# Rescheduling the shared-expert work under the routing phase, with earlier weight and gather prefetch, a four-slot final load ring and some work moved to GpSimd

A Trainium2 kernel in raw Bass, reviewed for correctness before it was run.

## The reference

~~~python
import numpy as np
import jax
import jax.numpy as jnp
def _softmax(x, axis=-1):
    return jax.nn.softmax(x, axis=axis)
def _gelu(x):
    return jax.nn.gelu(x, approximate=True)
def _silu(x):
    return jax.nn.silu(x)
def _sigmoid(x):
    return jax.nn.sigmoid(x)
def _layernorm(x, axis=-1, eps=1e-05):
    m = jnp.mean(x, axis=axis, keepdims=True)
    v = jnp.var(x, axis=axis, keepdims=True)
    return (x - m) / jnp.sqrt(v + eps)
def _scatter_add(tgt, idx, src, axis=0):
    return tgt.at[idx].add(src)
def _segment_sum(src, seg, n):
    return jax.ops.segment_sum(src, seg, n)
kernel_name = 'mk_sandwich_d1_jaxref_r4_d6cbc8'
def setup_inputs(seed: int=0):
    np.random.seed(seed)
    _w = jnp.asarray
    def _L0_attn_setup():
        import jax, jax.numpy as jnp
        import numpy as np
        B, T, D, N, R = (2, 512, 256, 16, 64)
        key = jax.random.key(seed)
        ks = jax.random.split(key, 8)
        sc = 0.02
        return {'x': jax.random.normal(ks[0], (B, T, D), jnp.float32), 'W_in': jax.random.normal(ks[1], (2 * D, D), jnp.float32) * sc, 'conv_w': jax.random.normal(ks[2], (D, 3), jnp.float32) * sc, 'W_x': jax.random.normal(ks[3], (R + 2 * N, D), jnp.float32) * sc, 'W_dt': jax.random.normal(ks[4], (D, R), jnp.float32) * sc, 'b_dt': jnp.ones((D,), jnp.float32), 'A_log': jnp.full((D, N), -2.0, jnp.float32), 'D_param': jnp.ones((D,), jnp.float32), 'W_C': jax.random.normal(ks[5], (D, N), jnp.float32) * sc, 'W_out': jax.random.normal(ks[6], (D, D), jnp.float32) * sc}
    _L0_attn_in = _L0_attn_setup()
    def _L0_ffn_setup():
        import jax, jax.numpy as jnp
        import numpy as np
        TOP_K = 2
        key = jax.random.key(seed)
        ks = jax.random.split(key, 6)
        B, S, H, F, E = (4, 512, 256, 1024, 8)
        x = jax.random.normal(ks[0], (B, S, H), dtype=jnp.float32)
        gate_w = jax.random.normal(ks[1], (E, H), dtype=jnp.float32) * 0.02
        W1 = jax.random.normal(ks[2], (E, H, F), dtype=jnp.float32) * (1.0 / np.sqrt(H))
        b1 = jnp.zeros((E, F), dtype=jnp.float32)
        W2 = jax.random.normal(ks[3], (E, F, H), dtype=jnp.float32) * (1.0 / np.sqrt(F))
        b2 = jnp.zeros((E, H), dtype=jnp.float32)
        sW1 = jax.random.normal(ks[4], (H, F), dtype=jnp.float32) * (1.0 / np.sqrt(H))
        sb1 = jnp.zeros((F,), dtype=jnp.float32)
        sW2 = jax.random.normal(ks[5], (F, H), dtype=jnp.float32) * (1.0 / np.sqrt(F))
        sb2 = jnp.zeros((H,), dtype=jnp.float32)
        return {'x': x, 'gate_w': gate_w, 'W1': W1, 'b1': b1, 'W2': W2, 'b2': b2, 'sW1': sW1, 'sb1': sb1, 'sW2': sW2, 'sb2': sb2}
    _L0_ffn_in = _L0_ffn_setup()
    _d = {'L0_attn_x': _L0_attn_in['x'], 'L0_attn_W_in': _L0_attn_in['W_in'], 'L0_attn_conv_w': _L0_attn_in['conv_w'], 'L0_attn_W_x': _L0_attn_in['W_x'], 'L0_attn_W_dt': _L0_attn_in['W_dt'], 'L0_attn_b_dt': _L0_attn_in['b_dt'], 'L0_attn_A_log': _L0_attn_in['A_log'], 'L0_attn_D_param': _L0_attn_in['D_param'], 'L0_attn_W_C': _L0_attn_in['W_C'], 'L0_attn_W_out': _L0_attn_in['W_out'], 'L0_ffn_gate_w': _L0_ffn_in['gate_w'], 'L0_ffn_W1': _L0_ffn_in['W1'], 'L0_ffn_b1': _L0_ffn_in['b1'], 'L0_ffn_W2': _L0_ffn_in['W2'], 'L0_ffn_b2': _L0_ffn_in['b2'], 'L0_ffn_sW1': _L0_ffn_in['sW1'], 'L0_ffn_sb1': _L0_ffn_in['sb1'], 'L0_ffn_sW2': _L0_ffn_in['sW2'], 'L0_ffn_sb2': _L0_ffn_in['sb2']}
    _x0 = _d['L0_attn_x']
    _d['L0_attn_x'] = jax.random.normal(jax.random.fold_in(jax.random.key(seed), 1), (4, 1024, 256), dtype=_x0.dtype)
    del _x0
    return _d
def reference(L0_attn_x, L0_attn_W_in, L0_attn_conv_w, L0_attn_W_x, L0_attn_W_dt, L0_attn_b_dt, L0_attn_A_log, L0_attn_D_param, L0_attn_W_C, L0_attn_W_out, L0_ffn_gate_w, L0_ffn_W1, L0_ffn_b1, L0_ffn_W2, L0_ffn_b2, L0_ffn_sW1, L0_ffn_sb1, L0_ffn_sW2, L0_ffn_sb2):
    def _L0_attn_ref(x, W_in, conv_w, W_x, W_dt, b_dt, A_log, D_param, W_C, W_out):
        import jax, jax.numpy as jnp
        import numpy as np
        B, T, D, N, R = (2, 512, 256, 16, 64)
        xz = jnp.einsum('btd,ed->bte', x, W_in)
        xc, z = jnp.split(xz, 2, axis=-1)
        xp = jnp.pad(xc, ((0, 0), (1, 1), (0, 0)))
        xconv = xp[:, :-2] * conv_w[:, 0] + xp[:, 1:-1] * conv_w[:, 1] + xp[:, 2:] * conv_w[:, 2]
        xs = jax.nn.silu(xconv)
        x_dbl = jnp.einsum('btd,ed->bte', xs, W_x)
        dt_param = x_dbl[..., :R]
        Bp = x_dbl[..., R:R + N]
        Cp = x_dbl[..., R + N:]
        dt = jax.nn.softplus(dt_param @ W_dt.T + b_dt) + 1e-05
        A_disc = jnp.exp(-jnp.exp(A_log)[None, None] * dt[..., None])
        Bx = Bp[:, :, None, :] * dt[..., None] * xs[..., None]
        C = Cp @ W_C.T
        def step(s, inp):
            A_t, Bx_t = inp
            s = A_t * s + Bx_t
            return (s, s.sum(-1))
        s0 = jnp.zeros((x.shape[0], D, N), x.dtype)
        _, ssum = jax.lax.scan(step, s0, (A_disc.transpose(1, 0, 2, 3), Bx.transpose(1, 0, 2, 3)))
        ssum = ssum.transpose(1, 0, 2)
        y = C * ssum + D_param * xs
        return jnp.einsum('btd,ed->bte', y, W_out) * jax.nn.silu(z)
    def _L0_ffn_ref(x, gate_w, W1, b1, W2, b2, sW1, sb1, sW2, sb2):
        import jax, jax.numpy as jnp
        import numpy as np
        TOP_K = 2
        B, S, H = x.shape
        E = gate_w.shape[0]
        x_flat = x.reshape(-1, H)
        logits = x_flat @ gate_w.T
        probs = jax.nn.softmax(logits.astype(jnp.float32), axis=-1)
        top_w, sel = jax.lax.top_k(probs, TOP_K)
        top_w = top_w / jnp.sum(top_w, axis=-1, keepdims=True)
        combine = jnp.sum(jax.nn.one_hot(sel, E, dtype=top_w.dtype) * top_w[..., None], axis=1)
        combine = combine.astype(x.dtype)
        h = jax.nn.gelu(jnp.einsum('th,ehf->tef', x_flat, W1) + b1[None], approximate=False)
        y = jnp.einsum('tef,efh->teh', h, W2) + b2[None]
        out = jnp.einsum('teh,te->th', y, combine)
        sh = jax.nn.gelu(x_flat @ sW1 + sb1, approximate=False)
        out = out + sh @ sW2 + sb2
        return out.reshape(B, S, H)
    x = L0_attn_x
    x = x + _layernorm(_L0_attn_ref(_layernorm(x, axis=-1), L0_attn_W_in, L0_attn_conv_w, L0_attn_W_x, L0_attn_W_dt, L0_attn_b_dt, L0_attn_A_log, L0_attn_D_param, L0_attn_W_C, L0_attn_W_out), axis=-1)
    x = x + _layernorm(_L0_ffn_ref(_layernorm(x, axis=-1), L0_ffn_gate_w, L0_ffn_W1, L0_ffn_b1, L0_ffn_W2, L0_ffn_b2, L0_ffn_sW1, L0_ffn_sb1, L0_ffn_sW2, L0_ffn_sb2), axis=-1)
    return x
_drawn_inputs = setup_inputs
def setup_inputs(seed=0):
    import zlib
    import numpy as np
    out = dict(_drawn_inputs(seed))
    spreads = {'L0_attn_b_dt': (1.0, 0.6),
     'L0_attn_A_log': (-2.0, 0.6),
     'L0_attn_D_param': (1.0, 0.2),
     'L0_ffn_b1': (0.0, 0.1),
     'L0_ffn_b2': (0.0, 0.1),
     'L0_ffn_sb1': (0.0, 0.1),
     'L0_ffn_sb2': (0.0, 0.1)}
    factors = {'L0_attn_W_x': 50.436, 'L0_attn_W_dt': 64.0, 'L0_attn_W_C': 47.309}
    for name, (base, spread) in spreads.items():
        noise = np.random.default_rng([zlib.crc32(name.encode()), seed]).standard_normal(out[name].shape)
        drawn = base * np.exp(spread * noise) if base else spread * noise
        out[name] = jnp.asarray(drawn.astype(out[name].dtype))
    for name, factor in factors.items():
        out[name] = (out[name] * factor).astype(out[name].dtype)
    return out
~~~

## The kernel before

This version passed the check below.

Parts that the change does not touch are left out, as marked.

~~~python
import concourse.bass as bass
from concourse import mybir
from contextlib import ExitStack
T, D, F, E, NB, TB = 4096, 256, 1024, 8, 4, 1024
NTOK = T // 128
ROWS = 256
NTILE = (2 * T + E * (ROWS - 1)) // ROWS
NCOL = NTILE * ROWS // 128
CI, CT, CO, CM8, CTH, CTI, CMH, CEP, CP, CR, CV = 0, 128, 256, 384, 392, 408, 448, 456, 457, 458, 586
CW = 650
class Queues:
    ENGINES = ("tensor", "vector", "scalar", "gpsimd", "sync")
    def __init__(self, sem):
        self.items = {e: [] for e in self.ENGINES}
        self.sems = {e: sem("s_" + e) for e in self.ENGINES}
        self.count = {e: 0 for e in self.ENGINES}
    def op(self, engine, fn, *after):
        self.count[engine] += 1
        self.items[engine].append((fn, after, self.sems[engine], 1))
        return (self.sems[engine], self.count[engine], engine)
    def bare(self, engine, fn, *after):
        self.items[engine].append((fn, after, None, 0))
    def dma(self, engine, lane, fn, *after):
        lane.count += 16
        self.items[engine].append((fn, after, lane.sem, 16))
# ... lines 26 to 39 left out
class Ring:
    def __init__(self, bufs):
        self.bufs, self.free, self.at = bufs, [() for _ in bufs], -1
        self.held = set()
    def take(self):
        assert len(self.held) < len(self.bufs)
        self.at = (self.at + 1) % len(self.bufs)
# ... lines 47 to 53 left out
def build(nc, x, W_inT, conv_w, W_xT, W_dtT, b_dt, A_log, D_param, W_CT, W_outT, gate_wT,
          W1, b1, W2, b2, sW1, sb1, sW2, sb2, cst, sel, out):
    f32, bf16, i32, u32 = mybir.dt.float32, mybir.dt.bfloat16, mybir.dt.int32, mybir.dt.uint32
    ALU, ACT, AX = mybir.AluOpType, mybir.ActivationFunctionType, mybir.AxisListType
    x1_d = nc.dram_tensor("x1_d", [T, D], f32, kind="Internal").ap()
    xn_d = nc.dram_tensor("xn_d", [T, D], f32, kind="Internal").ap()
    sh_d = nc.dram_tensor("sh_d", [T, D], f32, kind="Internal").ap()
    z_d = nc.dram_tensor("z_d", [2 * T, D], f32, kind="Internal").ap()
    ctx = ExitStack()
    with ctx:
        def sb(name, shape, dt=f32):
            return ctx.enter_context(nc.sbuf_tensor(name, shape, dt))
        def sem(name):
            return ctx.enter_context(nc.semaphore(name))
# ... lines 68 to 74 left out
        C = sb("C", [128, CW])
        SEL = sb("SEL", [96, 16], bf16)
# ... lines 77 to 95 left out
        texp = sb("texp", [128, NTILE], i32)
        idg = sb("idg", [128, NCOL], i32)
        ids = sb("ids", [128, NCOL], i32)
        stats2 = [sb(f"stats{i}", [128, 8, 6]) for i in range(2)]
        mv2 = [sb(f"mv{i}", [128, 8, 2]) for i in range(2)]
        rs2 = [sb(f"rs{i}", [128, 8]) for i in range(2)]
        nm2 = [sb(f"nm{i}", [128, 8]) for i in range(2)]
        ARENA = 45060
        arena = sb("arena", [128, ARENA])
        at = [0]
        def cut(n):
            at[0] += n
            assert at[0] <= ARENA, at[0]
            return arena[:, at[0] - n:at[0]]
        PSUM = ctx.enter_context(nc.psum_tensor("psum", [128, 8 * 512], f32))
        PS = [PSUM[:, 512 * i:512 * i + 512] for i in range(8)]
        def load(dst, src, name="w"):
            return dma("sync", lane(name), lambda e: e.dma_start(dst, src))
        def rows8(a):
            return a.rearrange("(j p) d -> p j d", p=128)
        ringN = Ring([cut(2048).rearrange("p (c t) -> p c t", c=2) for _ in range(2)])
        hT = cut(2048).rearrange("p (f t) -> p f t", f=8)
        ringO = Ring([cut(512).rearrange("p (j d) -> p j d", j=2) for _ in range(2)])
        kept = at[0]
        ringX1 = Ring([cut(512).rearrange("p (j d) -> p j d", j=2) for _ in range(2)])
        TA = cut(2052)
        TBb = cut(2048)
# ... lines 123 to 131 left out
        bst = [cut(512).bitcast(bf16) for _ in range(2)]
        ringA = Ring([cut(1024) for _ in range(4)])
        ringS = Ring([cut(1024) for _ in range(7)])
        PA, PB = cut(2048), cut(2048)
        yb = PA.rearrange("p (c t) -> p c t", c=2)
        gb = nb = PB.rearrange("p (j d) -> p j d", j=8)
        gen = Ring(PS[4:8])
        bbr = Ring([PSUM[:, 0:1024], PSUM[:, 1024:2048]])
        st = {"ln": 0, ("ln", 0): (), ("ln", 1): (), "TA": (), "TB": (), "PA": (), "PB": (), "hT": (), "u": [(), ()]}
        R = {}
        x_t = {}
        def load_x(b):
            for h in range(4):
                x_t[b, h] = dma("sync", lane(f"x{h}"), lambda e, h=h: e.dma_start(
                    xnb[:, 2 * h:2 * h + 2, :], rows8(x[b])[:, 2 * h:2 * h + 2, :]), *st["TA"])
        load_x(0)
        load(C[:, :], cst)
        load(cw[:, :, :], conv_w.rearrange("(c p) k -> p c k", p=128))
        t_c = load(wxz[:, :, :], W_inT.rearrange("(c p) e -> p c e", p=128))
        z_wx = op("gpsimd", lambda e: e.memset(wx[:, :, :], 0.0))
        wxv = W_xT.rearrange("(c p) e -> p c e", p=128)
        pieces = [(0, 0, 64), (64, 80, 16)] + [(80 + 32 * g, 64, 16) for g in range(3)]
        for to, fr, n in pieces:
            t_wx = dma("sync", lane("wx"), lambda e, to=to, fr=fr, n=n: e.dma_start(
                wx[:, :, to:to + n], wxv[:, :, fr:fr + n]), z_wx)
        load(wdc[0:64, :], W_dtT, "v")
# ... lines 158 to 163 left out
        t_v = load(wg[:, :, :], gate_wT.rearrange("(c p) e -> p c e", p=128), "v")
        load(s1[:, :, :], sW1.rearrange("(c p) f -> p c f", p=128), "s")
        load(s2[:, :, :], sW2.rearrange("(c p) h -> p c h", p=128), "s")
        load(sb1t[:, :], sb1, "s")
        t_s = load(sb2t[:, :], sb2.unsqueeze(0).to_broadcast([128, D]), "s")
        def exp_ln():
            q.bare("scalar", lambda e: e.preload_act_table_set("natural_log_exp_and_others"))
        exp_ln()
        t_ea = op("scalar", lambda e: e.activation(nea[:, :, :], nea[:, :, :], ACT.Exp), t_v)
        t_nea = op("vector", lambda e: e.tensor_scalar(
            nea[:, :, :], nea[:, :, :], -1.0, None, ALU.mult), t_ea)
        def layernorm(src, dst, w, *ready, free=()):
            u = st["ln"] = (st["ln"] + 1) % 2
            stats, mv, rs, nm = stats2[u], mv2[u], rs2[u], nm2[u]
            for j in range(8):
                t = op("vector", lambda e, j=j: e.bn_stats(stats[:, j, :], src(j)), *ready[j])
            for j in range(8):
                t = op("vector", lambda e, j=j: e.bn_aggr(mv[:, j, :], stats[:, j, :]), t, *st["ln", u])
            t = op("vector", lambda e: e.tensor_scalar(rs[:, :], mv[:, :, 1], eps, None, ALU.add), t)
            t = op("gpsimd", lambda e: e.tensor_tensor(rs[:, :], rs[:, :], mhalf, ALU.pow), t)
            yield
            t = op("vector", lambda e: e.scalar_tensor_tensor(
                nm[:, :], mv[:, :, 0], -1.0, rs[:, :], ALU.mult, ALU.mult), t)
            for j in range(8):
                w.append(op("scalar", lambda e, j=j: e.activation(
                    dst(j), src(j), ACT.Identity, bias=nm[:, j:j + 1], scale=rs[:, j:j + 1]), t, *free))
            st["ln", u] = (w[-1],)
            yield
            yield
        def transposed(src, dst, after, free, w):
# ... lines 194 to 198 left out
            for h in range(2):
                w.append([])
                for c in range(2):
                    i, ps, fr = gen.take()
                    for j in range(4):
                        t = op("tensor", lambda e, j=j, c=c, h=h, ps=ps: e.transpose(
                            ps[:, 128 * j:128 * j + 128], src(4 * h + j)[:, 128 * c:128 * c + 128],
                            ident), t_c, after[4 * h + j], *fr)
# ... lines 207 to 212 left out
        def prep_a(b):
            r = R[b] = {"xt": [], "a": []}
            w, xt, a = [], r["xt"], r["a"]
            yield from layernorm(lambda j: xnb[:, j, :], lambda j: xnb[:, j, :], w,
                                 *[(x_t[b, j // 2], t_c) for j in range(8)])
            yield from transposed(lambda j: xnb[:, j, :], xnT, w, st["TB"], xt)
            a += [op("gpsimd", lambda e: e.memset(xcp[:, :, 0:1], 0.0), xt[1][1]),
                  op("gpsimd", lambda e: e.memset(xcp[:, :, 1025:1026], 0.0), xt[1][1])]
            for c in range(2):
                for h in range(2):
                    i, ps, fr = gen.take()
                    for k in range(2):
                        t = op("tensor", lambda e, c=c, h=h, k=k, ps=ps: e.matmul(
                            ps, wxz[:, k, 128 * c:128 * c + 128],
                            xnT[:, k, 512 * h:512 * h + 512], start=k == 0, stop=k == 1), *xt[h], *fr)
                    t = op("scalar", lambda e, c=c, h=h, ps=ps: e.copy(
                        xcp[:, c, 1 + 512 * h:513 + 512 * h], ps), t, xt[1][1])
                    gen.give(i, t)
                    a.append(t)
                    yield
        def prep_b(b):
            p, r = b % 2, R[b]
            xt, a = r["xt"], r["a"]
            cv, txs = [], []
            def conv(c):
                t = op("vector", lambda e: e.tensor_scalar(
                    xs[p][:, c, :], xcp[:, c, 1:1025], cw[:, c, 1:2], None, ALU.mult), *a, *st.get(f"xs{p}", ()))
                t = op("vector", lambda e: e.scalar_tensor_tensor(
                    xs[p][:, c, :], xcp[:, c, 0:1024], cw[:, c, 0:1], xs[p][:, c, :], ALU.mult, ALU.add), t)
                cv.append(op("vector", lambda e: e.scalar_tensor_tensor(
                    xs[p][:, c, :], xcp[:, c, 2:1026], cw[:, c, 2:3], xs[p][:, c, :], ALU.mult, ALU.add), t))
            def gate():
                for g in range(4):
                    i, ps, fr = gen.take()
                    for j in range(2):
                        for k in range(2):
                            t = op("tensor", lambda e, g=g, j=j, k=k, ps=ps: e.matmul(
                                ps[:, 256 * j:256 * j + 256], xnT[:, k, 128 * (2 * g + j):128 * (2 * g + j) + 128],
                                wxz[:, k, 256:512], start=k == 0, stop=k == 1), *xt[1], *fr)
                    z = op("scalar", lambda e, g=g, ps=ps: e.copy(
                        zsl[p][:, 2 * g:2 * g + 2, :], ps), t, *st.get(f"zs{p}", ()))
# ... lines 254 to 331 left out
        Y = []
# ... lines 333 to 354 left out
        AHEAD, YOUT = 3, 2
        def main(b):
# ... lines 357 to 377 left out
            for k in range(32):
# ... lines 379 to 386 left out
                t = op("vector", lambda e, bb=bb, c=c: e.tensor_tensor(
                    bb, us[:, c, :], bb, ALU.mult), t_b, r["u", c])
                st["u"][c] = (t,)
                i_s, S, fs = ringS.take()
                ia, A, t_a = a_of[k]
                t_sc = op("vector", lambda e, A=A, bb=bb, S=S: e.tensor_tensor_scan(
                    S, A, bb, 0.0, ALU.mult, ALU.add), t_a, t, *fs)
                ringA.give(ia, t_sc)
# ... lines 395 to 397 left out
                else:
                    t_p = op("gpsimd", lambda e, S=S, S0=S0: e.tensor_tensor(S0, S0, S, ALU.add), t_p, t_sc)
                    ringS.give(i_s, t_p)
                if n == 15:
# ... lines 402 to 407 left out
        def post(b):
            p, r = b % 2, R[b]
            gt = []
            def gated(g, i, ps, t):
                t = op("vector", lambda e: e.tensor_tensor(
                    gb[:, 2 * g:2 * g + 2, :], zsl[p][:, 2 * g:2 * g + 2, :],
                    ps.rearrange("p (j d) -> p j d", j=2), ALU.mult), t, r["zs"], *st["PB"])
                gen.give(i, t)
                gt.extend([t, t])
            held = None
            for g in range(4):
                i, ps, fr = gen.take()
                for j in range(2):
                    for k in range(2):
                        t = op("tensor", lambda e, g=g, j=j, k=k, ps=ps: e.matmul(
                            ps[:, 256 * j:256 * j + 256], yb[:, k, 128 * (2 * g + j):128 * (2 * g + j) + 128],
                            wout[:, k, :], start=k == 0, stop=k == 1), r["y"], *fr)
                st["PA"] = (t,)
                if held:
                    gated(*held)
                held = (g, i, ps, t)
                yield
            gated(*held)
            st[f"zs{p}"] = r["gated"] = (gt[-1],)
            w = []
            yield from layernorm(lambda j: gb[:, j, :], lambda j: gb[:, j, :], w, *[(t,) for t in gt])
            ta = []
            for h in range(4):
                sl = slice(2 * h, 2 * h + 2)
                ix, X1, fx = ringX1.take()
                t_x = dma("sync", lane(f"X{ix}"), lambda e, X1=X1, sl=sl: e.dma_start(
                    X1, rows8(x[b])[:, sl, :]), *fx)
                ta.append(op("gpsimd", lambda e, sl=sl, X1=X1: e.tensor_tensor(
                    gb[:, sl, :], X1, gb[:, sl, :], ALU.add), w[2 * h + 1], t_x))
                ringX1.give(ix, ta[-1])
            o1 = dma("sync", lane("x1"), lambda e: e.dma_start(
                rows8(x1_d[TB * b:TB * (b + 1), :]), gb), ta[3])
            yield
            w = []
            yield from layernorm(lambda j: gb[:, j, :], lambda j: nb[:, j, :], w,
                                 *[(ta[j // 2],) for j in range(8)], free=(o1,))
            o2 = dma("sync", lane("xn"), lambda e: e.dma_start(
                rows8(xn_d[TB * b:TB * (b + 1), :]), nb), w[7])
            r["stored"] = (o1, o2)
            xt = []
            i_n, nT, fn = ringN.take()
            yield from transposed(lambda j: nb[:, j, :], nT, w, fn, xt)
            r["nT"] = (i_n, nT, xt)
            st["PB"] = (o2, xt[1][1])
            i, ps, fr = gen.take()
            for j in range(8):
                for k in range(2):
                    t = op("tensor", lambda e, j=j, k=k, ps=ps: e.matmul(
                        ps[:, 8 * j:8 * j + 8], nT[:, k, 128 * j:128 * j + 128], wg[:, k, :],
                        start=k == 0, stop=k == 1), *xt[j // 4], *fr)
            t = op("scalar", lambda e, ps=ps: e.copy(
                lg[:, 8 * b:8 * b + 8, :], ps[:, 0:64].rearrange("p (j e) -> p j e", j=8)), t)
            gen.give(i, t)
            r["lg"] = t
            yield
        def shared(b, direct=False):
            r = R[b]
            i_n, nT, nts = r["nT"]
            for g in range(4):
                xt = nts[g // 2]
                hw = []
                def out(f, i, ps, t):
                    for a in range(2):
                        t = op("scalar", lambda e, a=a: e.activation(
                            hT[:, f + a, :], ps[:, 256 * a:256 * a + 256], ACT.Gelu if direct else ACT.Identity,
                            bias=sb1t[:, f + a:f + a + 1]), t, *st["hT"])
                        hw.append(t)
                    gen.give(i, t)
                held = None
                for f in range(0, 8, 2):
                    i, ps, fr = gen.take()
                    for a in range(2):
                        for k in range(2):
                            t = op("tensor", lambda e, f=f + a, a=a, k=k, g=g, ps=ps: e.matmul(
                                ps[:, 256 * a:256 * a + 256], s1[:, k, 128 * f:128 * f + 128],
                                nT[:, k, 256 * g:256 * g + 256], start=k == 0, stop=k == 1), t_s, *xt, *fr)
                    if g == 3 and f == 6:
                        ringN.give(i_n, t, r["lg"])
                    if held:
                        out(*held)
                    held = (f, i, ps, t)
                    yield
                out(*held)
                if not direct:
                    hw = [op("scalar", lambda e: e.activation(hT, hT, ACT.Gelu), hw[7])] * 8
                    exp_ln()
                    yield
                    yield
                i, ps, fr = gen.take()
                for j in range(2):
                    for f in range(8):
                        t = op("tensor", lambda e, j=j, f=f, ps=ps: e.matmul(
                            ps[:, 256 * j:256 * j + 256], hT[:, f, 128 * j:128 * j + 128], s2[:, f, :],
                            start=f == 0, stop=f == 7), hw[f], *fr)
                        if f % 4 == 3:
                            yield
                st["hT"] = (t,)
                io, O, fo = ringO.take()
                for j in range(2):
                    t2 = op("vector", lambda e, j=j, ps=ps, O=O: e.tensor_tensor(
                        O[:, j, :], sb2t[:, :], ps[:, 256 * j:256 * j + 256], ALU.add), t, t_s, *fo)
                gen.give(i, t2)
                o = dma("sync", lane(f"sh{io}"), lambda e, g=g, O=O: e.dma_start(
                    rows8(sh_d[TB * b + 256 * g:TB * b + 256 * g + 256, :]), O), t2)
                ringO.give(io, o)
                r.setdefault("sh", []).append(o)
        def chain(*gens):
            for g in gens:
                yield from g
        def part(side, n):
            for _ in range(n):
                next(side, None)
        def experts():
            for b in range(NB - 1):
                while "lg" not in R.get(b, ()):
                    yield
                yield from shared(b)
        beside = experts()
        POST, PREP, NPOST, NPREP = 5, 11, 18, 17
        QUOTA = [0, 1, 1, 2]
        for _ in chain(prep_a(0), prep_b(0)):
            pass
        scaled(0, 0, "vector")
        for b in range(NB):
            ahead = prep_a(b + 1) if b + 1 < NB else iter(())
            late = prep_b(b + 1) if b + 1 < NB else iter(())
            behind = post(b - 1) if b else iter(())
            n_post = n_prep = 0
            for k, _ in enumerate(main(b)):
                if k >= POST:
                    want = -(-NPOST * (k + 1 - POST) // (31 - POST))
                    part(behind, want - n_post)
                    n_post = want
                if k < PREP:
                    part(ahead, 1)
                else:
                    part(ahead, 99)
                    while b and "gated" not in R[b - 1]:
                        part(behind, 1)
                    want = -(-NPREP * (k + 1 - PREP) // (31 - PREP))
                    part(late, want - n_prep)
                    n_prep = want
                part(beside, QUOTA[b])
            part(behind, 99)
            part(late, 99)
            if b + 1 < NB:
                scaled(b + 1, 0, "vector")
        for _ in yout():
            pass
        for _ in post(NB - 1):
            part(beside, 1)
        for _ in beside:
            pass
        last = [(q.sems[e], q.count[e], e) for e in q.ENGINES if q.count[e]]
        for b in range(NB):
            last += list(R[b]["stored"])
        fill = shared(NB - 1, direct=True)
        def filler(n):
            for _ in range(n):
                next(fill, None)
        at[0] = kept
        oh_at = at[0]
        OHp = cut(2 * 4096).rearrange("p (n m) -> p n m", m=128)
        OHq = cut(2 * 32 * NCOL).rearrange("p (n m) -> p n m", m=NCOL)
        rb = cut(256 * 12)
        at3 = [0]
# ... lines 579 to 594 left out
        posf, qf, pf = cut(64), cut(64), cut(64)
        vt, ve, vi = cut(NCOL), cut(NCOL), cut(NCOL).bitcast(i32)
        def dve(fn, *after):
            return op("vector", fn, *after)
        t = dve(lambda e: e.reduce_max(mx, lg[:, :, :], axis=AX.X), *last)
        t = dve(lambda e: e.tensor_tensor(v3(pr), lg[:, :, :], over_e(mx), ALU.subtract), t)
        t = op("scalar", lambda e: e.activation(pr, pr, ACT.Exp), t)
# ... lines 602 to 605 left out
            t = dve(lambda e: e.reduce_max(m, v3(pr), axis=AX.X), t)
            t = dve(lambda e: e.tensor_tensor(v3(eq), v3(pr), over_e(m), ALU.is_equal), t)
            t = dve(lambda e: e.tensor_tensor(v3(eq), v3(eq), over_j(iom8), ALU.mult), t)
            t = dve(lambda e: e.tensor_reduce(ix, v3(eq), axis=AX.X, op=ALU.min), t)
            return dve(lambda e: e.tensor_tensor(v3(oh), over_e(ix), over_j(iom8), ALU.is_equal), t)
        t = best(oh1, m1, t)
        t = dve(lambda e: e.scalar_tensor_tensor(pr, oh1, -2.0, pr, ALU.mult, ALU.add), t)
        t = best(oh2, m2, t)
        t_m = dve(lambda e: e.tensor_tensor(M, oh1, oh2, ALU.add), t)
        filler(5)
        op("tensor", lambda e: e.matmul(PS[0][:, 0:256], tri, M, start=True, stop=True), t_m, *last)
        t = op("tensor", lambda e: e.matmul(PS[1][:, 0:256], ones, M, start=True, stop=True), t_m)
        t = dve(lambda e: e.tensor_copy(tot, PS[1][:, 0:256]), t)
        dve(lambda e: e.tensor_copy(pre, PS[0][:, 0:256]))
        for x8 in range(8):
            t2 = dve(lambda e, x8=x8: e.tensor_tensor_scan(
                v3(inc)[:, :, x8], ones[:, 0:NTOK], v3(tot)[:, :, x8], 0.0, ALU.mult, ALU.add), t)
        t = dve(lambda e: e.tensor_copy(cnt[:, 0:8], v3(inc)[:, NTOK - 1, :]), t2)
        nt3 = ntb.rearrange("p (e i) -> p e i", i=16)
# ... lines 625 to 633 left out
        t = dve(lambda e: e.tensor_scalar(bs, ts, float(ROWS), None, ALU.mult), t)
        t_ex = dve(lambda e: e.tensor_scalar(texp[:, :], texf, 7.0, None, ALU.min), t8)
        t2 = dve(lambda e: e.tensor_tensor(pre, pre, inc, ALU.add), t2)
        t2 = dve(lambda e: e.tensor_tensor(pre, pre, tot, ALU.subtract), t2)
        t = dve(lambda e: e.tensor_tensor(v3(pre), v3(pre), over_j(bs), ALU.add), t, t2)
        for k, oh in enumerate((oh1, oh2)):
            t1 = dve(lambda e, oh=oh: e.tensor_tensor(oh, oh, pre, ALU.mult), t)
            t1 = dve(lambda e, k=k, oh=oh: e.reduce_sum(posf[:, 32 * k:32 * k + 32], v3(oh), axis=AX.X), t1)
        t = dve(lambda e: e.tensor_copy(posi, posf), t1)
        tq = dve(lambda e: e.tensor_scalar(qi, posi, 7, None, ALU.logical_shift_right), t)
        tp = dve(lambda e: e.tensor_scalar(pi, posi, 127, None, ALU.bitwise_and), t)
        tq = dve(lambda e: e.tensor_copy(qf, qi), tq)
        tp = dve(lambda e: e.tensor_copy(pf, pi), tp)
        filler(15)
        TAB = PS[2][:, 0:NCOL]
        for h in range(4):
            sl = slice(16 * h, 16 * h + 16)
            t = dve(lambda e, sl=sl: e.tensor_tensor(
                OHq[:, sl, :], qf[:, sl].unsqueeze(2).to_broadcast([128, 16, NCOL]),
                i128[:, 0:NCOL].unsqueeze(1).to_broadcast([128, 16, NCOL]), ALU.is_equal), tq)
            t1 = dve(lambda e, sl=sl: e.tensor_tensor(
                OHp[:, sl, :], pf[:, sl].unsqueeze(2).to_broadcast([128, 16, 128]),
                i128.unsqueeze(1).to_broadcast([128, 16, 128]), ALU.is_equal), tp)
            t = dve(lambda e, sl=sl: e.tensor_tensor(
                OHq[:, sl, :], OHq[:, sl, :], vtok[:, sl].unsqueeze(2).to_broadcast([128, 16, NCOL]), ALU.mult), t)
            for n in range(16 * h, 16 * h + 16):
                t2 = op("tensor", lambda e, n=n: e.matmul(
                    TAB, OHp[:, n, :], OHq[:, n, :], start=n == 0, stop=n == 63), t, t1)
            if h < 3:
                filler(3)
        for _ in fill:
            pass
        t = dve(lambda e: e.tensor_scalar(vt, TAB, float(2 * T), None, ALU.add), t2)
        t_v2 = dve(lambda e: e.tensor_copy(ids[:, :], vt), t)
        t_idg = dve(lambda e: e.tensor_scalar(idg[:, :], ids[:, :], T - 1, None, ALU.bitwise_and), t_v2)
        t = dve(lambda e: e.tensor_tensor(z, m1, m2, ALU.add))
        t = dve(lambda e: e.reciprocal(z, z), t)
        dve(lambda e: e.tensor_tensor(wts[:, 0, :], m1, z, ALU.mult), t)
        t_w = dve(lambda e: e.tensor_tensor(wts[:, 1, :], m2, z, ALU.mult), t)
        w1v = W1.rearrange("e (c p) f -> e p c f", p=128)
        w2v = W2.rearrange("e (c p) h -> e p c h", p=128)
        NW = 2
        ringW = Ring([(cut(2048).rearrange("p (c f) -> p c f", c=2),
                       cut(2048).rearrange("p (c h) -> p c h", c=8), cut(8), cut(256)) for _ in range(NW)])
        ringG = Ring([cut(512).rearrange("p (j d) -> p j d", j=2) for _ in range(3)])
        ringX = Ring([cut(512).rearrange("p (c t) -> p c t", c=2) for _ in range(2)])
        ringH = Ring([cut(2048).rearrange("p (f t) -> p f t", f=8) for _ in range(2)])
        ringY = Ring([cut(512).rearrange("p (j d) -> p j d", j=2) for _ in range(3)])
        pX, pH, pY = Ring(PS[0:2]), Ring(PS[3:6]), Ring(PS[6:8])
        done = [(q.sems[e], q.count[e], e) for e in ("tensor", "scalar", "vector")]
        regs = {}
        def read(i):
            def fn(e):
                regs[i] = e.value_load(texp[0:1, i:i + 1], min_val=0, max_val=E - 1)
                return e.dma_start(Ws[i][1][0], w1v[bass.ds(regs[i], 1)].squeeze(0))
            return fn
        def piece(i, n, src):
            return lambda e: e.dma_start(Ws[i][1][n], src(regs[i]))
        Ws, G, XT = {}, {}, {}
        def weights(i):
            iw, W, fw = ringW.take()
            Ws[i] = (iw, W)
            ln = lane(f"W{iw}")
            dma("sync", ln, read(i), t_ex, *fw, *last)
            dma("sync", ln, piece(i, 1, lambda v: w2v[bass.ds(v, 1)].squeeze(0)))
            dma("sync", ln, piece(i, 2, lambda v: b1[bass.ds(v, 1)].squeeze(0)))
            Ws[i] += (dma("sync", ln, piece(i, 3, lambda v: b2[bass.ds(v, 1)].to_broadcast([128, D]))),)
        def gather(i):
            ig, g, fg = ringG.take()
            for j in range(2):
                t = dma("gpsimd", lane(f"G{ig}"), lambda e, g=g, j=j: e.indirect_dma_start(
                    g[:, j, :], None, xn_d,
                    bass.IndirectOffsetOnAxis(ap=idg[:, 2 * i + j:2 * i + j + 1].bitcast(u32), axis=0)),
                    t_idg, *fg, *last)
            G[i] = (ig, g, t)
        def turn(i):
            ig, g, t_g = G[i]
            ix_, ps, fr = pX.take()
            for c in range(2):
                for j in range(2):
                    t = op("tensor", lambda e, c=c, j=j, ps=ps, g=g: e.transpose(
                        ps[:, 256 * c + 128 * j:256 * c + 128 * j + 128], g[:, j, 128 * c:128 * c + 128],
                        ident), t_g, *done, *fr)
            ringG.give(ig, t)
            ixs, xT, fx = ringX.take()
            t_x = op("vector", lambda e, ps=ps, xT=xT: e.tensor_copy(
                xT, ps.rearrange("p (c t) -> p c t", c=2)), t, *fx)
            pX.give(ix_, t_x)
            XT[i] = (ixs, xT, t_x)
        for i in range(min(NW, NTILE)):
            weights(i)
        for i in range(3):
            gather(i)
        turn(0)
        scat = []
        for i in range(NTILE):
            iw, (w1, w2, bb1, bb2), t_wt = Ws[i]
            ixs, xT, t_x = XT[i]
            ih, h, fh = ringH.take()
            hw = []
            for f in range(0, 8, 2):
                ip, ps, fr = pH.take()
                for a in range(2):
                    for k in range(2):
                        t = op("tensor", lambda e, f=f + a, a=a, k=k, ps=ps, w1=w1, xT=xT: e.matmul(
                            ps[:, 256 * a:256 * a + 256], w1[:, k, 128 * f:128 * f + 128], xT[:, k, :],
                            start=k == 0, stop=k == 1), t_x, t_wt, *fr)
# ... lines 741 to 746 left out
            if i + 1 < NTILE:
                turn(i + 1)
            ip, ps, fr = pY.take()
            for j in range(2):
                for f in range(8):
                    t = op("tensor", lambda e, j=j, f=f, ps=ps, h=h, w2=w2: e.matmul(
                        ps[:, 256 * j:256 * j + 256], h[:, f, 128 * j:128 * j + 128], w2[:, f, :],
                        start=f == 0, stop=f == 7), hw[f], *fr)
            ringH.give(ih, t)
            iy, y, fy = ringY.take()
            for j in range(2):
                t2 = op("vector", lambda e, j=j, ps=ps, y=y, bb2=bb2: e.tensor_tensor(
                    y[:, j, :], bb2, ps[:, 256 * j:256 * j + 256], ALU.add), t, t_wt, *fy)
            pY.give(ip, t2)
# ... lines 761 to 763 left out
            for j in range(2):
                o = dma("gpsimd", lane(f"Y{iy}"), lambda e, i=i, j=j, y=y: e.indirect_dma_start(
                    z_d, bass.IndirectOffsetOnAxis(ap=ids[:, 2 * i + j:2 * i + j + 1].bitcast(u32), axis=0),
                    y[:, j, :], None, bounds_check=2 * T - 1, oob_is_err=False), t2, t_v2)
            ringY.give(iy, o)
            scat = (scat + [o])[-3:]
            if i + NW < NTILE:
                weights(i + NW)
        at[0] = oh_at
        ringL = Ring([tuple(cut(2048).rearrange("p (j d) -> p j d", j=8) for _ in range(2)) for _ in range(3)])
        assert at[0] <= oh_at + 2 * 4096 + 2 * 32 * NCOL
        at[0] = 0
        ringZ = Ring([tuple(cut(512).rearrange("p (j d) -> p j d", j=2) for _ in range(2)) for _ in range(6)])
        assert at[0] <= kept
        free_z = [*done, *[t for b in range(NB) for t in R[b]["sh"]]]
        Lb = {}
        for b in range(NB):
            if b < 3:
                Lb[b] = ringL.take()
        def load_l(b):
            il, (XX, S), fl = Lb[b]
            rows = slice(TB * b, TB * (b + 1))
            dma("sync", lane(f"L{il}"), lambda e, rows=rows, S=S: e.dma_start(
                S, rows8(sh_d[rows, :])), *done, *R[b]["sh"], *fl)
            Lb[b] += (dma("sync", lane(f"L{il}"), lambda e, rows=rows, XX=XX: e.dma_start(
                XX, rows8(x1_d[rows, :])), *R[b]["stored"], *fl),)
        for b in range(3):
            load_l(b)
        def finish(b, norm, w):
            il, (XX, S), fl, t_l = Lb[b]
            for _ in norm:
                pass
            outs = []
            for h in range(4):
                sl = slice(2 * h, 2 * h + 2)
                t = dve(lambda e, sl=sl: e.tensor_tensor(
                    XX[:, sl, :], XX[:, sl, :], S[:, sl, :], ALU.add), w[2 * h + 1], t_l)
                outs.append(dma("sync", lane(f"out{h}"), lambda e, sl=sl: e.dma_start(
                    rows8(out[b])[:, sl, :], XX[:, sl, :]), t))
            ringL.give(il, *outs)
        held = None
        for b in range(NB):
            if b == 3:
                Lb[b] = ringL.take()
                load_l(b)
            il, (XX, S), fl, t_l = Lb[b]
            sw = []
            for g in range(4):
                iz, Z, fz = ringZ.take()
                for k in range(2):
                    r0 = T * k + TB * b + 256 * g
                    t_z = dma("sync", lane(f"Z{iz}"), lambda e, k=k, Z=Z, r0=r0: e.dma_start(
                        Z[k], rows8(z_d[r0:r0 + 256, :])), *scat, *last, *fz)
                for j in range(2 * g, 2 * g + 2):
                    n = 8 * b + j
# ... lines 819 to 831 left out
        block = ctx.enter_context(nc.Block())
        @block.tensor
        def _(eng):
            q.play("tensor", eng)
        @block.vector
        def _(eng):
            q.play("vector", eng)
        @block.scalar
        def _(eng):
            q.play("scalar", eng)
        @block.gpsimd
        def _(eng):
            q.play("gpsimd", eng)
        @block.sync
        def _(eng):
            q.play("sync", eng)
            for ln in lanes.values():
                eng.wait_ge(ln.sem, ln.count)
def kernel(**inputs):
    import numpy as np
# ... lines 852 to 889 left out
    aps = {n: nc.dram_tensor(n, v.shape, mb.dt.from_np(v.dtype), kind="ExternalInput").ap()
           for n, v in arrays.items()}
    out = nc.dram_tensor("out", (NB, TB, D), mb.dt.float32, kind="ExternalOutput").ap()
# ... lines 893 to 896 left out
~~~

## The change

The change fills the routing phase with the rest of the shared-expert work. The unfinished part of `beside` is chained with `shared(NB - 1)` into one filler stream, and each group of 256 tokens chooses between the direct Gelu and the staged Identity-then-Gelu form according to `st["direct"]`. Expert weights and the first gathers are issued before the filler is drained, and the final phase loads all four batches at once into a larger ring that reuses the routing area. The negation of `nea` and the last residual add move to GpSimd to relieve the Vector engine.

~~~diff
--- before.py
+++ after.py
@@ -169,9 +169,9 @@
         def exp_ln():
             q.bare("scalar", lambda e: e.preload_act_table_set("natural_log_exp_and_others"))
         exp_ln()
         t_ea = op("scalar", lambda e: e.activation(nea[:, :, :], nea[:, :, :], ACT.Exp), t_v)
-        t_nea = op("vector", lambda e: e.tensor_scalar(
+        t_nea = op("gpsimd", lambda e: e.tensor_scalar(
             nea[:, :, :], nea[:, :, :], -1.0, None, ALU.mult), t_ea)
         def layernorm(src, dst, w, *ready, free=()):
             u = st["ln"] = (st["ln"] + 1) % 2
             stats, mv, rs, nm = stats2[u], mv2[u], rs2[u], nm2[u]
@@ -464,13 +464,13 @@
                 lg[:, 8 * b:8 * b + 8, :], ps[:, 0:64].rearrange("p (j e) -> p j e", j=8)), t)
             gen.give(i, t)
             r["lg"] = t
             yield
-        def shared(b, direct=False):
+        def shared(b):
             r = R[b]
             i_n, nT, nts = r["nT"]
             for g in range(4):
-                xt = nts[g // 2]
+                xt, direct = nts[g // 2], "direct" in st
                 hw = []
                 def out(f, i, ps, t):
                     for a in range(2):
                         t = op("scalar", lambda e, a=a: e.activation(
@@ -495,8 +495,9 @@
                 out(*held)
                 if not direct:
                     hw = [op("scalar", lambda e: e.activation(hT, hT, ACT.Gelu), hw[7])] * 8
                     exp_ln()
+                    yield
                     yield
                     yield
                 i, ps, fr = gen.take()
                 for j in range(2):
@@ -527,9 +528,9 @@
                 while "lg" not in R.get(b, ()):
                     yield
                 yield from shared(b)
         beside = experts()
-        POST, PREP, NPOST, NPREP = 5, 11, 18, 17
+        POST, PREP, NPOST, NPREP = 5, 9, 18, 17
         QUOTA = [0, 1, 1, 2]
         for _ in chain(prep_a(0), prep_b(0)):
             pass
         scaled(0, 0, "vector")
@@ -560,14 +561,13 @@
         for _ in yout():
             pass
         for _ in post(NB - 1):
             part(beside, 1)
-        for _ in beside:
-            pass
+        st["direct"] = True
         last = [(q.sems[e], q.count[e], e) for e in q.ENGINES if q.count[e]]
         for b in range(NB):
             last += list(R[b]["stored"])
-        fill = shared(NB - 1, direct=True)
+        fill = chain(beside, shared(NB - 1))
         def filler(n):
             for _ in range(n):
                 next(fill, None)
         at[0] = kept
@@ -611,9 +611,10 @@
         t = best(oh1, m1, t)
         t = dve(lambda e: e.scalar_tensor_tensor(pr, oh1, -2.0, pr, ALU.mult, ALU.add), t)
         t = best(oh2, m2, t)
         t_m = dve(lambda e: e.tensor_tensor(M, oh1, oh2, ALU.add), t)
-        filler(5)
+        FILL = 4
+        filler(8)
         op("tensor", lambda e: e.matmul(PS[0][:, 0:256], tri, M, start=True, stop=True), t_m, *last)
         t = op("tensor", lambda e: e.matmul(PS[1][:, 0:256], ones, M, start=True, stop=True), t_m)
         t = dve(lambda e: e.tensor_copy(tot, PS[1][:, 0:256]), t)
         dve(lambda e: e.tensor_copy(pre, PS[0][:, 0:256]))
@@ -643,9 +644,8 @@
         tq = dve(lambda e: e.tensor_scalar(qi, posi, 7, None, ALU.logical_shift_right), t)
         tp = dve(lambda e: e.tensor_scalar(pi, posi, 127, None, ALU.bitwise_and), t)
         tq = dve(lambda e: e.tensor_copy(qf, qi), tq)
         tp = dve(lambda e: e.tensor_copy(pf, pi), tp)
-        filler(15)
         TAB = PS[2][:, 0:NCOL]
         for h in range(4):
             sl = slice(16 * h, 16 * h + 16)
             t = dve(lambda e, sl=sl: e.tensor_tensor(
@@ -655,22 +655,20 @@
                 OHp[:, sl, :], pf[:, sl].unsqueeze(2).to_broadcast([128, 16, 128]),
                 i128.unsqueeze(1).to_broadcast([128, 16, 128]), ALU.is_equal), tp)
             t = dve(lambda e, sl=sl: e.tensor_tensor(
                 OHq[:, sl, :], OHq[:, sl, :], vtok[:, sl].unsqueeze(2).to_broadcast([128, 16, NCOL]), ALU.mult), t)
+            filler(FILL)
             for n in range(16 * h, 16 * h + 16):
                 t2 = op("tensor", lambda e, n=n: e.matmul(
                     TAB, OHp[:, n, :], OHq[:, n, :], start=n == 0, stop=n == 63), t, t1)
-            if h < 3:
-                filler(3)
-        for _ in fill:
-            pass
         t = dve(lambda e: e.tensor_scalar(vt, TAB, float(2 * T), None, ALU.add), t2)
         t_v2 = dve(lambda e: e.tensor_copy(ids[:, :], vt), t)
         t_idg = dve(lambda e: e.tensor_scalar(idg[:, :], ids[:, :], T - 1, None, ALU.bitwise_and), t_v2)
         t = dve(lambda e: e.tensor_tensor(z, m1, m2, ALU.add))
         t = dve(lambda e: e.reciprocal(z, z), t)
         dve(lambda e: e.tensor_tensor(wts[:, 0, :], m1, z, ALU.mult), t)
         t_w = dve(lambda e: e.tensor_tensor(wts[:, 1, :], m2, z, ALU.mult), t)
+        routing_end = at[0]
         w1v = W1.rearrange("e (c p) f -> e p c f", p=128)
         w2v = W2.rearrange("e (c p) h -> e p c h", p=128)
         NW = 2
         ringW = Ring([(cut(2048).rearrange("p (c f) -> p c f", c=2),
@@ -679,9 +677,9 @@
         ringX = Ring([cut(512).rearrange("p (c t) -> p c t", c=2) for _ in range(2)])
         ringH = Ring([cut(2048).rearrange("p (f t) -> p f t", f=8) for _ in range(2)])
         ringY = Ring([cut(512).rearrange("p (j d) -> p j d", j=2) for _ in range(3)])
         pX, pH, pY = Ring(PS[0:2]), Ring(PS[3:6]), Ring(PS[6:8])
-        done = [(q.sems[e], q.count[e], e) for e in ("tensor", "scalar", "vector")]
+        table = [(q.sems["vector"], q.count["vector"], "vector")]
         regs = {}
         def read(i):
             def fn(e):
                 regs[i] = e.value_load(texp[0:1, i:i + 1], min_val=0, max_val=E - 1)
@@ -693,9 +691,9 @@
         def weights(i):
             iw, W, fw = ringW.take()
             Ws[i] = (iw, W)
             ln = lane(f"W{iw}")
-            dma("sync", ln, read(i), t_ex, *fw, *last)
+            dma("sync", ln, read(i), t_ex, *fw, *table, *last)
             dma("sync", ln, piece(i, 1, lambda v: w2v[bass.ds(v, 1)].squeeze(0)))
             dma("sync", ln, piece(i, 2, lambda v: b1[bass.ds(v, 1)].squeeze(0)))
             Ws[i] += (dma("sync", ln, piece(i, 3, lambda v: b2[bass.ds(v, 1)].to_broadcast([128, D]))),)
         def gather(i):
@@ -703,9 +701,9 @@
             for j in range(2):
                 t = dma("gpsimd", lane(f"G{ig}"), lambda e, g=g, j=j: e.indirect_dma_start(
                     g[:, j, :], None, xn_d,
                     bass.IndirectOffsetOnAxis(ap=idg[:, 2 * i + j:2 * i + j + 1].bitcast(u32), axis=0)),
-                    t_idg, *fg, *last)
+                    t_idg, *fg, *table, *last)
             G[i] = (ig, g, t)
         def turn(i):
             ig, g, t_g = G[i]
             ix_, ps, fr = pX.take()
@@ -723,8 +721,11 @@
         for i in range(min(NW, NTILE)):
             weights(i)
         for i in range(3):
             gather(i)
+        for _ in fill:
+            pass
+        done = [(q.sems[e], q.count[e], e) for e in ("tensor", "scalar", "vector")]
         turn(0)
         scat = []
         for i in range(NTILE):
             iw, (w1, w2, bb1, bb2), t_wt = Ws[i]
@@ -769,44 +770,40 @@
             scat = (scat + [o])[-3:]
             if i + NW < NTILE:
                 weights(i + NW)
         at[0] = oh_at
-        ringL = Ring([tuple(cut(2048).rearrange("p (j d) -> p j d", j=8) for _ in range(2)) for _ in range(3)])
-        assert at[0] <= oh_at + 2 * 4096 + 2 * 32 * NCOL
+        ringL = Ring([tuple(cut(2048).rearrange("p (j d) -> p j d", j=8) for _ in range(2)) for _ in range(NB)])
+        assert at[0] <= routing_end
         at[0] = 0
         ringZ = Ring([tuple(cut(512).rearrange("p (j d) -> p j d", j=2) for _ in range(2)) for _ in range(6)])
         assert at[0] <= kept
         free_z = [*done, *[t for b in range(NB) for t in R[b]["sh"]]]
         Lb = {}
         for b in range(NB):
-            if b < 3:
-                Lb[b] = ringL.take()
+            Lb[b] = ringL.take()
         def load_l(b):
             il, (XX, S), fl = Lb[b]
             rows = slice(TB * b, TB * (b + 1))
             dma("sync", lane(f"L{il}"), lambda e, rows=rows, S=S: e.dma_start(
                 S, rows8(sh_d[rows, :])), *done, *R[b]["sh"], *fl)
             Lb[b] += (dma("sync", lane(f"L{il}"), lambda e, rows=rows, XX=XX: e.dma_start(
                 XX, rows8(x1_d[rows, :])), *R[b]["stored"], *fl),)
-        for b in range(3):
+        for b in range(NB):
             load_l(b)
         def finish(b, norm, w):
             il, (XX, S), fl, t_l = Lb[b]
             for _ in norm:
                 pass
             outs = []
             for h in range(4):
                 sl = slice(2 * h, 2 * h + 2)
-                t = dve(lambda e, sl=sl: e.tensor_tensor(
+                t = op("gpsimd", lambda e, sl=sl: e.tensor_tensor(
                     XX[:, sl, :], XX[:, sl, :], S[:, sl, :], ALU.add), w[2 * h + 1], t_l)
                 outs.append(dma("sync", lane(f"out{h}"), lambda e, sl=sl: e.dma_start(
                     rows8(out[b])[:, sl, :], XX[:, sl, :]), t))
             ringL.give(il, *outs)
         held = None
         for b in range(NB):
-            if b == 3:
-                Lb[b] = ringL.take()
-                load_l(b)
             il, (XX, S), fl, t_l = Lb[b]
             sw = []
             for g in range(4):
                 iz, Z, fz = ringZ.take()
~~~

## The check

The check is the build for the chip, then a run in the instruction-level simulator with its race detector on. The run must end, and the outputs must be finite and agree with the reference within bounds. The ways it can end:

A. it passes
B. a data race: two accesses to the same memory (SBUF, PSUM or DRAM) that nothing orders, a PSUM bank conflict among them
C. a semaphore race: a wait that different increments can meet, or an increment or clear that is not ordered with a wait and can change what the wait sees
D. deadlock or hang: instructions wait on each other for ever, whether the build finds the cycle, the simulator stops, or the run times out
E. NaN or inf turns up in an output or on the way
F. wrong values: finite, but they differ from the reference by more than the check allows
G. a read of memory that was never written or still holds another tile's data, or an access out of bounds
H. the build refuses the kernel: no space, an operand or instruction that the hardware rules do not allow, or a check of the builder such as low-precision accumulation
I. the chip stops the program with an error

## The review, before the run

**Deferred lambdas in `shared` (least trust).** `op` only stores `fn`; the lambdas run in `q.play`, after all Python emission has ended. Inside `out`, the lambda contains `ACT.Gelu if direct else ACT.Identity`. `f`, `ps` and `i` are parameters of `out`, and `a` is bound as a default. `direct` is a free variable of `shared`.

Before the change, `direct` was a constant argument. Now `xt, direct = nts[g // 2], "direct" in st` rebinds it for every `g`. At play time, every activation of one `shared(b)` call sees the value from that call's last group. The branch `if not direct:` that appends the whole-tile Gelu is evaluated at emission, so it keeps the per-group value. The two disagree if the flag flips inside one call.

Whether it flips there:
- A staged group has 4 + 3 + 4 = 11 yields, so a staged `shared` call has 44.
- `prep_a` fits 11 yields if `transposed` yields 4 times. On that count `post` has about 16, and `lg` is set near k = 25.
- With about 32 yields per `main`, `beside` gets about 7 useful steps in main(1), 32 in main(2) and 64 in main(3).
- `shared(0)` and `shared(1)` use 88 steps. `shared(2)` starts near k = 25 of main(3) and makes about 14 steps, then about 16 more beside `post(3)`, for about 30.
- Group 3 starts at step 34, so `st["direct"] = True` lands while group 2 is open.
- With 31 yields per `main`, or 18 per `post`, the count is about 26 or 27, still inside group 2.

Groups 0 to 2 of batch 2 are therefore emitted as staged, and group 3 as direct. At play, the Identity ops of groups 0 to 2 become Gelu, and the appended `e.activation(hT, hT, ACT.Gelu)` applies it again. That affects 768 tokens. At a preactivation of 1, the hidden value falls from 0.84 to about 0.67. The hidden error is roughly 0.11 rms against 0.65, and the following layernorm does not remove it. The result is finite, and no ordering changes.

**`last` taken before the rest of `beside`.** The remaining shared work touches `ringN`, `hT`, `ringO` and PS[4:8]. The first three lie below `kept`; routing uses PS[0:3]. Safe.

**PSUM handover.** `done` is now taken after `for _ in fill: pass`. `turn(0)` waits on it, and later PE work follows in queue order, so pH and pY are safe. TAB in PS[2] accumulates across filler matmuls in other banks. The Trainium skill's PSUM page limits the flag clearing to the written bank and quadrants. Safe.

**Early weights and gathers.** They wait on `t_ex` or `t_idg`, plus `table` and `last`. Their buffers start at `routing_end`. Shared stores queued later on sync do not feed `table`, so there is no cycle. Every wait names an operation emitted earlier.

**Four-slot `ringL`.** NTILE = 39 and NCOL = 78. The routing cuts total at least 8192 + 4992 + 3072 + 192 + 234 = 16682 columns, and the ring needs 16384, so the assertion holds. The loads wait on `done`, which covers the tensor, scalar and vector users of `rb`. This relies on `wts` being its own tensor, as its indexing suggests; its declaration is not shown.

**`ringZ`.** Its 6144 columns cover `ringN` and `hT`. Sync has already waited on `done` in `load_l`. Safe.

**`ringN` occupancy.** The slot is released at step 37 of a staged `shared` call, so batch 0 is freed before `post(2)` takes one, and batch 1 before `post(3)` does. Safe.

**GpSimd moves.** `t_nea` carries its own token. `finish` waits on `w[2 * h + 1]` and `t_l`, and the output DMA waits on the GpSimd token. Both are plain fp32 SBUF operations.

**PREP = 9.** The `"gated"` loop still runs before `prep_b`. Hidden buffer guards and the occupancy of `gen` leave some doubt.

Chances: A 6%, B 5%, C 1%, D 1%, E 1%, F 81%, G 1%, H 4%, I 0%.

Forecast: F

## The result

The version gave wrong values.

~~~text
output 0 (4, 1024, 256): relative error 3.281e-02 (under 2e-2 is asked for); farthest at (2, 533, 236): -0.7360141277313232 for -0.2513415515422821
~~~

## The repair

A later version passed the same check. Against the failing version:

~~~diff
--- before.py
+++ after.py
@@ -464,23 +464,24 @@
                 lg[:, 8 * b:8 * b + 8, :], ps[:, 0:64].rearrange("p (j e) -> p j e", j=8)), t)
             gen.give(i, t)
             r["lg"] = t
             yield
         def shared(b):
             r = R[b]
             i_n, nT, nts = r["nT"]
             for g in range(4):
                 xt, direct = nts[g // 2], "direct" in st
+                fn = ACT.Gelu if direct else ACT.Identity
                 hw = []
-                def out(f, i, ps, t):
+                def out(f, i, ps, t, fn=fn):
                     for a in range(2):
                         t = op("scalar", lambda e, a=a: e.activation(
-                            hT[:, f + a, :], ps[:, 256 * a:256 * a + 256], ACT.Gelu if direct else ACT.Identity,
+                            hT[:, f + a, :], ps[:, 256 * a:256 * a + 256], fn,
                             bias=sb1t[:, f + a:f + a + 1]), t, *st["hT"])
                         hw.append(t)
                     gen.give(i, t)
                 held = None
                 for f in range(0, 8, 2):
                     i, ps, fr = gen.take()
                     for a in range(2):
                         for k in range(2):
                             t = op("tensor", lambda e, f=f + a, a=a, k=k, g=g, ps=ps: e.matmul(
@@ -790,19 +791,19 @@
         for b in range(NB):
             load_l(b)
         def finish(b, norm, w):
             il, (XX, S), fl, t_l = Lb[b]
             for _ in norm:
                 pass
             outs = []
             for h in range(4):
                 sl = slice(2 * h, 2 * h + 2)
-                t = op("gpsimd", lambda e, sl=sl: e.tensor_tensor(
+                t = dve(lambda e, sl=sl: e.tensor_tensor(
                     XX[:, sl, :], XX[:, sl, :], S[:, sl, :], ALU.add), w[2 * h + 1], t_l)
                 outs.append(dma("sync", lane(f"out{h}"), lambda e, sl=sl: e.dma_start(
                     rows8(out[b])[:, sl, :], XX[:, sl, :]), t))
             ringL.give(il, *outs)
         held = None
         for b in range(NB):
             il, (XX, S), fl, t_l = Lb[b]
             sw = []
             for g in range(4):
~~~

## Which parts matter

Each of these was run through the same check:

- only the part of the repair at lines 473 to 477 (from `hw = []`) of the failing version: passed the check
- only the part of the repair at lines 799 to 799 (from `t = op("gpsimd", lambda e, sl=sl: e.tensor_tensor(`) of the failing version: gave wrong values, as before

## Why

**The fault.** In `shared`, the line `xt, direct = nts[g // 2], "direct" in st` assigns `direct` once per group. The flag is then used at two different times.

- `if not direct:` runs at emission, so it sees the value for its own group.
- `ACT.Gelu if direct else ACT.Identity` stands inside the lambda passed to `op`. `op` appends `fn` to `self.items` without calling it, and the queues are played in the block functions at the end of `build`. By then the variable holds the value from the last group of that call of `shared`.

Before the change, `direct` was an argument that stayed the same for a whole call. Late evaluation was therefore harmless.

**Order of events.**
1. `beside` is no longer drained straight after `post(NB - 1)`. `st["direct"] = True` is set while a call of `shared` is suspended.
2. `fill = chain(beside, shared(NB - 1))` resumes that same call, so its later groups read the flag as True.
3. The earlier groups of the call were emitted as staged, each with the extra `e.activation(hT, hT, ACT.Gelu)` in the queue.
4. At play, their eight bias activations read True and issue Gelu instead of Identity. The appended Gelu is then applied to a value that has already been through Gelu.

The instruction count, tokens and buffers are the same as intended. The check therefore reports finite wrong values and no race or hang.

**The message.** The farthest element is `(2, 533, 236)`. Each group covers 256 tokens, and 533 lies in 512 to 767, which is group 2 of batch 2. For that group to be wrong by this cause, group 2 must have been emitted as staged and group 3 as direct. The flag therefore turned between those two readings.

Groups 0 and 1 come earlier in the same call and were staged too, so 768 of 4096 tokens should be affected. Each call of `shared` has its own `direct`. Calls 0 and 1 would have ended with it False throughout, and call 3 has it True throughout, so neither case mixes the two forms.

For a preactivation of 1, one Gelu gives 0.84 and a second gives about 0.67. The shared result is summed per token before the final layernorm, so the error reaches the output.

**The repair.** `fn = ACT.Gelu if direct else ACT.Identity` makes the choice at emission. `def out(f, i, ps, t, fn=fn)` then binds it as a default for that group's `out`. The lambda reads the local `fn` of that one call of `out`, which no later group rebinds. The two uses of the flag now agree, so this cures the fault. Applied alone, this part passed the check.

The other part moves the last residual add in `finish` from `op("gpsimd", ...)` back to `dve(...)`. Applied alone, it gave wrong values as before. The first part passed with the add still on GpSimd, so this line has nothing to do with the failure.

**Not settled.** The message names only one element, so errors in groups 0 and 1 follow from the code and were not displayed. The exact yield at which the flag turned depends partly on lines left out. The formula behind the relative error of 3.281e-02 is not shown.

## On a chip

A chip would most likely give the same wrong values, because the wrong activation function is fixed in the instruction stream when the queues are played and timing plays no part. This rests on the code; no chip run is shown.

## The review in hindsight

The review found the fault and the right letter. The deciding step was to separate emission time from play time: "The branch `if not direct:` that appends the whole-tile Gelu is evaluated at emission, so it keeps the per-group value."

It then asked whether the flag could change inside one call, and counted 11 yields per staged group with group 3 starting at step 34. Its estimate of about 26 to 30 steps placed the flip in group 2 of batch 2. The reported element at row 533 of batch 2 fits that.

The exact step count used assumed yields in left-out code and is not confirmed. The result shows only the interval between two readings of the flag.

The review gave a hidden-layer error of about 0.11 against 0.65, but did not carry it through to an output error. The size needed to fail the check was therefore judged, not worked out.

It closed the GpSimd residual add with "`finish` waits on `w[2 * h + 1]` and `t_l`, and the output DMA waits on the GpSimd token." The run of the first repair part alone, which kept that add on GpSimd and passed, agrees.

## What to carry to other kernels

Where instructions are recorded as lambdas and played later, check every free variable when a constant argument becomes a value reassigned in a loop. Bind the choice at emission, as the passing repair does with a default argument.

When one flag steers both emitted structure and a deferred lambda, ask whether it can change while a generator is suspended. If the two uses disagree, the counts and waits can all stay right and only the numbers go wrong. Map the reported index back to its batch and group, since that can show between which two steps the flag turned.
